# Final layer computed as row outputs in PSUM, batched over tiles, with a batch-major sample layout and a reordered PE step list

A Trainium2 kernel in raw Bass, reviewed for correctness before it was run.

## The reference

~~~python
import numpy as np
import jax
import jax.numpy as jnp
def _softmax(x, axis=-1):
    return jax.nn.softmax(x, axis=axis)
def _gelu(x):
    return jax.nn.gelu(x, approximate=True)
def _silu(x):
    return jax.nn.silu(x)
def _sigmoid(x):
    return jax.nn.sigmoid(x)
def _layernorm(x, axis=-1, eps=1e-05):
    m = jnp.mean(x, axis=axis, keepdims=True)
    v = jnp.var(x, axis=axis, keepdims=True)
    return (x - m) / jnp.sqrt(v + eps)
def _scatter_add(tgt, idx, src, axis=0):
    return tgt.at[idx].add(src)
def _segment_sum(src, seg, n):
    return jax.ops.segment_sum(src, seg, n)
kernel_name = 'mk_dlrm_tower_d1_rec_r8_cc8c44'
def setup_inputs(seed: int=0):
    np.random.seed(seed)
    _w = jnp.asarray
    def _rec_inputs():
        import jax
        import jax.numpy as jnp
        _tk = jax.random.key(seed)
        dense_ctx = jax.random.normal(jax.random.fold_in(_tk, 190), (512, 16), jnp.float32)
        ids = jnp.stack([jax.random.randint(jax.random.fold_in(_tk, 200 + f), (512,), 0, v, jnp.int32) for f, v in enumerate([125000, 12500, 12500, 1250, 1000, 1250, 1000, 1000, 1000, 1250, 1250, 1000, 1000, 1250, 1250, 1000, 1250, 12500, 1250, 1250, 1000, 1000, 1250, 12500, 12500, 12500, 12500])], axis=1)
        tbl_0 = 0.05 * jax.random.normal(jax.random.fold_in(_tk, 500 + 0), (125000, 128), jnp.float32)
        tbl_1 = 0.05 * jax.random.normal(jax.random.fold_in(_tk, 500 + 1), (12500, 128), jnp.float32)
        tbl_2 = 0.05 * jax.random.normal(jax.random.fold_in(_tk, 500 + 2), (12500, 128), jnp.float32)
        tbl_3 = 0.05 * jax.random.normal(jax.random.fold_in(_tk, 500 + 3), (1250, 128), jnp.float32)
        tbl_4 = 0.05 * jax.random.normal(jax.random.fold_in(_tk, 500 + 4), (1000, 128), jnp.float32)
        tbl_5 = 0.05 * jax.random.normal(jax.random.fold_in(_tk, 500 + 5), (1250, 128), jnp.float32)
        tbl_6 = 0.05 * jax.random.normal(jax.random.fold_in(_tk, 500 + 6), (1000, 128), jnp.float32)
        tbl_7 = 0.05 * jax.random.normal(jax.random.fold_in(_tk, 500 + 7), (1000, 128), jnp.float32)
        tbl_8 = 0.05 * jax.random.normal(jax.random.fold_in(_tk, 500 + 8), (1000, 128), jnp.float32)
        tbl_9 = 0.05 * jax.random.normal(jax.random.fold_in(_tk, 500 + 9), (1250, 128), jnp.float32)
        tbl_10 = 0.05 * jax.random.normal(jax.random.fold_in(_tk, 500 + 10), (1250, 128), jnp.float32)
        tbl_11 = 0.05 * jax.random.normal(jax.random.fold_in(_tk, 500 + 11), (1000, 128), jnp.float32)
        tbl_12 = 0.05 * jax.random.normal(jax.random.fold_in(_tk, 500 + 12), (1000, 128), jnp.float32)
        tbl_13 = 0.05 * jax.random.normal(jax.random.fold_in(_tk, 500 + 13), (1250, 128), jnp.float32)
        tbl_14 = 0.05 * jax.random.normal(jax.random.fold_in(_tk, 500 + 14), (1250, 128), jnp.float32)
        tbl_15 = 0.05 * jax.random.normal(jax.random.fold_in(_tk, 500 + 15), (1000, 128), jnp.float32)
        tbl_16 = 0.05 * jax.random.normal(jax.random.fold_in(_tk, 500 + 16), (1250, 128), jnp.float32)
        tbl_17 = 0.05 * jax.random.normal(jax.random.fold_in(_tk, 500 + 17), (12500, 128), jnp.float32)
        tbl_18 = 0.05 * jax.random.normal(jax.random.fold_in(_tk, 500 + 18), (1250, 128), jnp.float32)
        tbl_19 = 0.05 * jax.random.normal(jax.random.fold_in(_tk, 500 + 19), (1250, 128), jnp.float32)
        tbl_20 = 0.05 * jax.random.normal(jax.random.fold_in(_tk, 500 + 20), (1000, 128), jnp.float32)
        tbl_21 = 0.05 * jax.random.normal(jax.random.fold_in(_tk, 500 + 21), (1000, 128), jnp.float32)
        tbl_22 = 0.05 * jax.random.normal(jax.random.fold_in(_tk, 500 + 22), (1250, 128), jnp.float32)
        tbl_23 = 0.05 * jax.random.normal(jax.random.fold_in(_tk, 500 + 23), (12500, 128), jnp.float32)
        tbl_24 = 0.05 * jax.random.normal(jax.random.fold_in(_tk, 500 + 24), (12500, 128), jnp.float32)
        tbl_25 = 0.05 * jax.random.normal(jax.random.fold_in(_tk, 500 + 25), (12500, 128), jnp.float32)
        tbl_26 = 0.05 * jax.random.normal(jax.random.fold_in(_tk, 500 + 26), (12500, 128), jnp.float32)
        _rk = jax.random.fold_in(_tk, 7)
        W_top1 = 0.0521996 * jax.random.normal(jax.random.fold_in(_tk, 801), (367, 512), jnp.float32)
        W_top2 = 0.0441942 * jax.random.normal(jax.random.fold_in(_tk, 802), (512, 256), jnp.float32)
        W_top3 = 0.0625 * jax.random.normal(jax.random.fold_in(_tk, 803), (256, 1), jnp.float32)
        b_top1 = jnp.zeros((512,), jnp.float32)
        b_top2 = jnp.zeros((256,), jnp.float32)
        return (dense_ctx, ids, tbl_0, tbl_1, tbl_2, tbl_3, tbl_4, tbl_5, tbl_6, tbl_7, tbl_8, tbl_9, tbl_10, tbl_11, tbl_12, tbl_13, tbl_14, tbl_15, tbl_16, tbl_17, tbl_18, tbl_19, tbl_20, tbl_21, tbl_22, tbl_23, tbl_24, tbl_25, tbl_26, W_top1, b_top1, W_top2, b_top2, W_top3)
    dense_ctx, ids, tbl_0, tbl_1, tbl_2, tbl_3, tbl_4, tbl_5, tbl_6, tbl_7, tbl_8, tbl_9, tbl_10, tbl_11, tbl_12, tbl_13, tbl_14, tbl_15, tbl_16, tbl_17, tbl_18, tbl_19, tbl_20, tbl_21, tbl_22, tbl_23, tbl_24, tbl_25, tbl_26, W_top1, b_top1, W_top2, b_top2, W_top3 = _rec_inputs()
    def _L0_rec_setup():
        import jax, jax.numpy as jnp
        import numpy as np
        def _tri_indices(num_feas):
            return np.array([i * num_feas + j for j in range(1, num_feas) for i in range(j)], dtype=np.int32)
        key = jax.random.key(seed)
        batch, num_feas, embed_dim = (2048, 27, 128)
        inputs = jax.random.normal(key, (batch, num_feas, embed_dim), dtype=jnp.float32)
        return {'inputs': inputs, 'num_feas': num_feas}
    _L0_rec_all = _L0_rec_setup()
    _L0_rec_in = {k: v for k, v in _L0_rec_all.items() if k in ()}
    del _L0_rec_all
    return {'dense_ctx': dense_ctx, 'ids': ids, 'tbl_0': tbl_0, 'tbl_1': tbl_1, 'tbl_2': tbl_2, 'tbl_3': tbl_3, 'tbl_4': tbl_4, 'tbl_5': tbl_5, 'tbl_6': tbl_6, 'tbl_7': tbl_7, 'tbl_8': tbl_8, 'tbl_9': tbl_9, 'tbl_10': tbl_10, 'tbl_11': tbl_11, 'tbl_12': tbl_12, 'tbl_13': tbl_13, 'tbl_14': tbl_14, 'tbl_15': tbl_15, 'tbl_16': tbl_16, 'tbl_17': tbl_17, 'tbl_18': tbl_18, 'tbl_19': tbl_19, 'tbl_20': tbl_20, 'tbl_21': tbl_21, 'tbl_22': tbl_22, 'tbl_23': tbl_23, 'tbl_24': tbl_24, 'tbl_25': tbl_25, 'tbl_26': tbl_26, 'W_top1': W_top1, 'b_top1': b_top1, 'W_top2': W_top2, 'b_top2': b_top2, 'W_top3': W_top3}
def reference(dense_ctx, ids, tbl_0, tbl_1, tbl_2, tbl_3, tbl_4, tbl_5, tbl_6, tbl_7, tbl_8, tbl_9, tbl_10, tbl_11, tbl_12, tbl_13, tbl_14, tbl_15, tbl_16, tbl_17, tbl_18, tbl_19, tbl_20, tbl_21, tbl_22, tbl_23, tbl_24, tbl_25, tbl_26, W_top1, b_top1, W_top2, b_top2, W_top3):
    import jax
    import jax.numpy as jnp
    def _L0_rec_ref(inputs, num_feas):
        import jax, jax.numpy as jnp
        import numpy as np
        def _tri_indices(num_feas):
            return np.array([i * num_feas + j for j in range(1, num_feas) for i in range(j)], dtype=np.int32)
        dot = jnp.einsum('bnd,bmd->bnm', inputs, inputs)
        idx = jnp.asarray(_tri_indices(num_feas))
        flat = dot.reshape(inputs.shape[0], num_feas * num_feas)
        return flat[:, idx]
    e = jnp.stack([tbl_0[ids[:, 0]], tbl_1[ids[:, 1]], tbl_2[ids[:, 2]], tbl_3[ids[:, 3]], tbl_4[ids[:, 4]], tbl_5[ids[:, 5]], tbl_6[ids[:, 6]], tbl_7[ids[:, 7]], tbl_8[ids[:, 8]], tbl_9[ids[:, 9]], tbl_10[ids[:, 10]], tbl_11[ids[:, 11]], tbl_12[ids[:, 12]], tbl_13[ids[:, 13]], tbl_14[ids[:, 14]], tbl_15[ids[:, 15]], tbl_16[ids[:, 16]], tbl_17[ids[:, 17]], tbl_18[ids[:, 18]], tbl_19[ids[:, 19]], tbl_20[ids[:, 20]], tbl_21[ids[:, 21]], tbl_22[ids[:, 22]], tbl_23[ids[:, 23]], tbl_24[ids[:, 24]], tbl_25[ids[:, 25]], tbl_26[ids[:, 26]]], axis=1)
    z = _L0_rec_ref(e, 27)
    z = z.reshape(z.shape[0], -1)
    h = jnp.concatenate([z, dense_ctx], axis=1)
    h = jnp.maximum(h @ W_top1 + b_top1, 0.0)
    h = jnp.maximum(h @ W_top2 + b_top2, 0.0)
    y = h @ W_top3
    return y
_drawn_inputs = setup_inputs
def setup_inputs(seed=0):
    import zlib
    import numpy as np
    out = dict(_drawn_inputs(seed))
    spreads = {'b_top1': (0.0, 0.1), 'b_top2': (0.0, 0.1)}
    factors = {}
    for name, (base, spread) in spreads.items():
        noise = np.random.default_rng([zlib.crc32(name.encode()), seed]).standard_normal(out[name].shape)
        drawn = base * np.exp(spread * noise) if base else spread * noise
        out[name] = jnp.asarray(drawn.astype(out[name].dtype))
    for name, factor in factors.items():
        out[name] = (out[name] * factor).astype(out[name].dtype)
    return out
~~~

## The kernel before

This version passed the check below.

~~~python
from contextlib import ExitStack
import numpy as np
import concourse.bass as bass
from concourse import mybir
F32 = mybir.dt.float32
F32R = mybir.dt.float32r
I32 = mybir.dt.int32
ALU = mybir.AluOpType
ACT = mybir.ActivationFunctionType
P = 128
QUAD = 32
QUADS = P // QUAD
LOOKED_UP_TABLES = [4, 6, 3, 7, 8, 5, 11, 12, 9, 15, 20, 21]
PLACES = [f for f in range(27) if f not in LOOKED_UP_TABLES] + LOOKED_UP_TABLES
LOOKED_UP = [*range(27 - len(LOOKED_UP_TABLES), 27)]
ROWS_K = 125
def runs(features):
    out = []
    for n, f in enumerate(features):
        if out and out[-1][1] + out[-1][2] == f:
            out[-1][2] += 1
        else:
            out.append([n, f, 1])
    return out
SLOTS = 7
MOVED_SLOTS = 3
K_SLOTS = SLOTS - MOVED_SLOTS
SHORT = QUADS * MOVED_SLOTS - 2
GAP = QUAD - SHORT
def laid_w1(W1, pair_rows):
    n_out, CTX_ROWS = W1.shape[1], (W1.shape[0] - len(pair_rows)) // 2
    laid = np.zeros((P, K_SLOTS, n_out), W1.dtype)
    row = 0
    for j in range(1, len(PLACES)):
        a, q = divmod(j + 1, QUADS)
        at = QUAD * q + (GAP if a < MOVED_SLOTS else 0)
        laid[at:at + j, a if a < MOVED_SLOTS else a - MOVED_SLOTS] = W1[pair_rows[row:row + j]]
        row += j
    for q in range(2):
        laid[QUAD * q + GAP:QUAD * q + GAP + CTX_ROWS, 0] = W1[row:row + CTX_ROWS]
        row += CTX_ROWS
    return laid.reshape(P, -1)
def build_tower(nc, ids, ids_looked_up, dense_ctx_t, tables, W1, b1, W2, b2, W3, out):
    batch, FEATS = ids.shape
    D = tables[0].shape[1]
    TILES = batch // P
    CTX = dense_ctx_t.shape[0]
    H1, H2 = W2.shape
    H1C, H2C = H1 // P, H2 // P
    assert SLOTS == (FEATS - 1 + 1) // QUADS + 1
    UNMOVED = K_SLOTS - 1
    assert QUADS * 2 * MOVED_SLOTS - 2 <= GAP
    FIRST_SLOT = [1, 1, 0, 0]
    CTX_ROWS = CTX // 2
    assert CTX_ROWS <= SHORT
    gathered_features = [f for f in range(FEATS) if f not in LOOKED_UP]
    FGROUPS = [gathered_features[n:n + 4] for n in range(0, len(gathered_features), 4)]
    NFG = len(FGROUPS)
    def group(t, g):
        return FGROUPS[g]
    def rows_gathered(t, g):
        return 16 * sum(len(group(i, g)) for i in range(t + 1))
    NK = len(LOOKED_UP)
    assert NFG == 4
    CHS = [tables[f].shape[0] // ROWS_K for f in LOOKED_UP]
    SIZES = sorted(set(CHS))
    SPRAY = 120
    EMB_RING = 3
    RING = 3
    EARLY = 2
    WARM = 4
    FILL = 2
    DVE_CHS = [ch - 1 for ch in CHS]
    SG = QUADS
    HALF = 2
    UNITS = 2
    GROUPS = P // SG // UNITS
    COLS = FEATS - 1
    WIDTH = HALF * COLS
    ROWS = QUAD * (HALF - 1) + COLS
    PITCH = HALF * QUAD
    assert WIDTH <= PITCH and GROUPS * PITCH * 4 <= 2 * 2048
    with ExitStack() as ctx:
        def sb(name, shape, dt=F32):
            return ctx.enter_context(nc.sbuf_tensor(name, shape, dt))
        def pb(name, shape):
            return ctx.enter_context(nc.psum_tensor(name, shape, F32))
        def sem(name):
            return ctx.enter_context(nc.semaphore(name))
        ids_sb = sb("ids_sb", [P, TILES, FEATS], I32)
        emb = sb("emb", [P, EMB_RING, sum(map(len, FGROUPS)), D])
        embT = sb("embT", [P, TILES, P, QUAD])
        table = sb("table", [P, RING, SIZES[-1], D])
        id_rows_r = sb("id_rows_r", [P, batch], F32R)
        pick = sb("pick", [P, NK], F32R)
        idrel = sb("idrel", [P, 2, batch])
        hi = sb("hi", [P, 2, SIZES[-1], D], F32R)
        lo = sb("lo", [P, 2, SIZES[-1], D], F32R)
        onehot = sb("onehot", [P, 2, SIZES[-1] * batch], F32R)
        base_i = sb("base_i", [P, 2], I32)
        base_f = sb("base_f", [P, 2])
        pairs = sb("pairs", [P, 2, SLOTS, P])
        w1_sb = sb("w1_sb", [P, K_SLOTS, H1])
        w2_sb = sb("w2_sb", [P, H1C, H2])
        w3_sb = sb("w3_sb", [P, H2C])
        b1_sb = sb("b1_sb", [P, H1C])
        b2_sb = sb("b2_sb", [P, H2C])
        h1T = sb("h1T", [P, 2, H1C, P])
        h2T = sb("h2T", [P, 2, H2C, P])
        y_sb = sb("y_sb", [P, TILES])
        ident = sb("ident", [P, P])
        blank = sb("blank", [P, P])
        warm = sb("warm", [P, 1])
        chunk = sb("chunk", [P, 2])
        near = sb("near", [P, batch])
        id_rows = sb("id_rows", [P, batch], I32)
        tr_ps = pb("tr_ps", [P, 2, 4, P])
        gram_ps = pb("gram_ps", [P, UNITS, GROUPS * PITCH])
        acc = pb("acc", [P, 2, 4 * P])
        ids_loaded = sem("ids_loaded")
        first_part_loaded = sem("first_part_loaded")
        table_loaded = [sem(f"table_loaded{r}") for r in range(RING)]
        gathered = [sem(f"gathered{g}") for g in range(NFG)]
        pads_zeroed = sem("pads_zeroed")
        blank_ready = sem("blank_ready")
        ident_zero = sem("ident_zero")
        ident_ready = sem("ident_ready")
        base_i_ready = sem("base_i_ready")
        base_f_ready = sem("base_f_ready")
        first_idrel_ready = sem("first_idrel_ready")
        idrel_ready = sem("idrel_ready")
        near_ready = sem("near_ready")
        chunk_ready = sem("chunk_ready")
        weights_loaded = sem("weights_loaded")
        w1_loaded = sem("w1_loaded")
        onehot_by_dve = sem("onehot_by_dve")
        onehot_by_act = sem("onehot_by_act")
        id_rows_loaded = sem("id_rows_loaded")
        id_rows_zeroed = sem("id_rows_zeroed")
        id_rows_ready = sem("id_rows_ready")
        pick_ready = sem("pick_ready")
        ids_spread = sem("ids_spread")
        hi_ready = sem("hi_ready")
        lo_ready = sem("lo_ready")
        looked_up = sem("looked_up")
        vectors_out = sem("vectors_out")
        transposed = sem("transposed")
        embT_by = [sem("embT_by_dve"), sem("embT_by_act")]
        gram_done = sem("gram_done")
        pairs_by_dve = sem("pairs_by_dve")
        pairs_by_act = sem("pairs_by_act")
        rows_moved = [sem("rows_moved0"), sem("rows_moved1")]
        pairs_zeroed = sem("pairs_zeroed")
        ctx_loaded = sem("ctx_loaded")
        h1_done = sem("h1_done")
        relu1_by_act = sem("relu1_by_act")
        relu1_by_dve = sem("relu1_by_dve")
        h2_done = sem("h2_done")
        relu2_by_act = sem("relu2_by_act")
        relu2_by_dve = sem("relu2_by_dve")
        y_done = sem("y_done")
        y_copied = sem("y_copied")
        stored = sem("stored")
        ORDER = [(t, g) for t in range(TILES) for g in range(NFG)]
        AT_LOOKUP = {2: ORDER[0], 4: ORDER[1], 5: ORDER[2], 7: ORDER[3], 8: ORDER[4], 9: ORDER[5], 10: ORDER[6]}
        def tr(t, groups):
            return [("transposes", t, g) for g in groups if (t, g) in ORDER[len(AT_LOOKUP):]]
        STEPS = tr(1, [3]) + [("gram", 0, 0), ("gram", 0, 1), ("gram", 1, 0)] + tr(2, [0]) + [("gram", 1, 1)] + tr(2, [1])
        STEPS += [("h1", 0, None)] + tr(2, [2, 3]) + [("h2", 0, None), ("gram", 2, 0), ("y", 0, None), ("gram", 2, 1)]
        STEPS += tr(3, [0]) + [("h1", 1, None)] + tr(3, [1, 2]) + [("h2", 1, None)] + tr(3, [3]) + [("y", 1, None)]
        t = TILES - 1
        STEPS += [("gram", t, 0), ("gram", t, 1), ("h1", t - 1, None), ("h1 unmoved slot", t, None), ("h2", t - 1, None),
                  ("h1", t, None), ("y", t - 1, None), ("h2", t, None), ("y", t, None)]
        MOVES = QUADS
        def parts(k):
            return [slice(0, CHS[k] // 2), slice(CHS[k] // 2, CHS[k])] if k < EARLY else [slice(0, CHS[k])]
        def parts_to(k):
            return k + min(k, EARLY)
        def one_hot(k, c):
            return onehot[0:ROWS_K, k % 2, batch * c:batch * (c + 1)]
        def spread_ps(k):
            return gram_ps[:, k % 2, 0:batch]
        def own(k):
            n = SIZES.index(CHS[k])
            return slice(n, n + 1)
        def tr_index(t, g):
            return t * NFG + g
        LAST = TILES - 1
        Y_AT = 3 * P
        def h1_ps(t, n):
            return acc[:, n // 2, P * (n % 2):P * (n % 2 + 1)] if t < LAST else gram_ps[:, n // 2, batch * (n % 2):batch * (n % 2) + P]
        def h2_ps(t, m):
            return tr_ps[:, m, 0, :] if t == LAST - 1 else acc[:, m, 2 * P:3 * P]
        def y_ps(t):
            return acc[:, 0, Y_AT + t:Y_AT + t + 1] if t < LAST - 1 else gram_ps[:, 0, t:t + 1]
        def h1_read(t, n):
            return H1C * t + (n + 1 if t == LAST else 2 * (n // 2 + 1))
        block = ctx.enter_context(nc.Block())
        @block.sync
        def _(sp):
            def load_table(k):
                f, r = LOOKED_UP[k], k % RING
                if k == EARLY:
                    sp.wait_ge(table_loaded[0], 16 * 2)
                if k >= RING:
                    sp.wait_ge(lo_ready, parts_to(k - RING + 1))
                src = tables[f].rearrange("(p c) d -> p c d", c=CHS[k])
                for n, c in enumerate(parts(k) if k == 0 else [slice(0, CHS[k])]):
                    landed = first_part_loaded if k == 0 and n == 0 else table_loaded[r]
                    sp.dma_start(table[0:SPRAY, r, c, :], src[0:SPRAY, c, :]).then_inc(landed, 16)
                    sp.dma_start(table[SPRAY:ROWS_K, r, c, :], src[SPRAY:, c, :]).then_inc(landed, 16)
            sp.dma_start(ids_sb[:, :, :], ids.rearrange("(p t) f -> p t f", t=TILES)).then_inc(ids_loaded, 16)
            for k in range(RING):
                load_table(k)
            def load_context(t):
                for q in range(2):
                    sp.dma_start(pairs[QUAD * q:QUAD * q + CTX_ROWS, t % 2, 0, :],
                                 dense_ctx_t[CTX_ROWS * q:CTX_ROWS * (q + 1), t, :]).then_inc(ctx_loaded, 16)
            sp.dma_start(b1_sb[:, :], b1).then_inc(weights_loaded, 16)
            sp.dma_start(b2_sb[:, :], b2).then_inc(weights_loaded, 16)
            sp.dma_start(w3_sb[:, :], W3).then_inc(weights_loaded, 16)
            for k in range(RING, NK):
                load_table(k)
            sp.dma_start(w1_sb[:, :, :], W1.rearrange("p (a n) -> p a n", a=K_SLOTS)).then_inc(w1_loaded, 16)
            sp.dma_start(w2_sb[:, :, :], W2.rearrange("(c k) n -> k c n", k=P)).then_inc(weights_loaded, 16)
            sp.wait_ge(pairs_zeroed, 1)
            load_context(0)
            load_context(1)
            for t in range(TILES):
                sp.wait_ge(ctx_loaded, 16 * 2 * min(t + 2, TILES))
                for q in range(QUADS):
                    sp.wait_ge(pairs_by_dve, QUADS * (UNITS * (t + 1) - 1) + q + 1)
                    sp.wait_ge(pairs_by_act, QUADS * (UNITS * (t + 1) - 1) + q + 1)
                    sp.dma_start(pairs[QUAD * q + GAP:QUAD * (q + 1), t % 2, MOVED_SLOTS:2 * MOVED_SLOTS, :],
                                 pairs[QUAD * q:QUAD * q + SHORT, t % 2, 0:MOVED_SLOTS, :]).then_inc(rows_moved[t % 2], 16)
                if t + 2 < TILES:
                    sp.wait_ge(rows_moved[t % 2], 16 * MOVES * (t // 2 + 1))
                    load_context(t + 2)
            sp.wait_ge(y_copied, 2)
            sp.dma_start(out.rearrange("(p t) o -> p (t o)", t=TILES), y_sb[:, :]).then_inc(stored, 16)
            sp.wait_ge(stored, 16)
        @block.gpsimd
        def _(pool):
            for n, ch in enumerate(SIZES):
                nc.gpsimd.iota(base_i[:, n:n + 1], pattern=[[0, 1]], base=0,
                               channel_multiplier=-ch).then_inc(base_i_ready, 1)
            nc.gpsimd.memset(ident[:, :], 0.0).then_inc(ident_zero, 1)
            pool.wait_ge(ident_zero, 1)
            nc.gpsimd.affine_select(out=ident[:, :], in_=ident[:, :], compare_op=ALU.not_equal, fill=1.0,
                                    base=0, pattern=[[-1, P]], channel_multiplier=1).then_inc(ident_ready, 1)
            pool.wait_ge(ids_loaded, 16)
            for t in range(TILES):
                for g in range(NFG):
                    if t > 0:
                        pool.wait_ge(gathered[g], rows_gathered(t - 1, g))
                    if t >= EMB_RING:
                        pool.wait_ge(transposed, tr_index(t - EMB_RING, g) + 1)
                    for f in group(t, g):
                        pool.indirect_dma_start(emb[:, t % EMB_RING, gathered_features.index(f), :], None, tables[f],
                                                bass.IndirectOffsetOnAxis(ids_sb[:, t, f:f + 1], 0),
                                                ).then_inc(gathered[g], 16)
        @block.tensor
        def _(pe):
            def transposes(t, g):
                n = tr_index(t, g)
                pe.wait_ge(gathered[g], rows_gathered(t, g))
                if n >= 2:
                    pe.wait_ge(embT_by[n % 2], n // 2)
                first = sum(map(len, FGROUPS[:g]))
                for k in range(len(group(t, g))):
                    last = nc.tensor.transpose(tr_ps[:, n % 2, k, :], emb[:, t % EMB_RING, first + k, :], ident[:, :])
                last.then_inc(transposed, 1)
            def spread_ids(k):
                if k == 2:
                    pe.wait_ge(first_idrel_ready, 1)
                if k >= 3:
                    pe.wait_ge(idrel_ready, k - 2)
                nc.tensor.matmul(spread_ps(k), pick[:, k:k + 1].broadcast_to([P, P]), id_rows_r[:, :],
                                 start=True, stop=True).then_inc(ids_spread, 1)
            def look_up(k):
                b = k % 2
                if k >= 2:
                    pe.wait_ge(vectors_out, k - 1)
                def high(c):
                    for n, part in enumerate(parts(k)):
                        if c == part.start:
                            pe.wait_ge(hi_ready, parts_to(k) + n + 1)
                    if c < DVE_CHS[k]:
                        pe.wait_ge(onehot_by_dve, sum(DVE_CHS[:k]) + c + 1)
                    else:
                        pe.wait_ge(onehot_by_act, k + 1)
                    return nc.tensor.matmul(acc[:, b, 0:batch], hi[0:ROWS_K, b, c, :], one_hot(k, c),
                                            start=(c == 0), stop=False)
                def low(c):
                    for n, part in enumerate(parts(k)):
                        if c == part.start:
                            pe.wait_ge(lo_ready, parts_to(k) + n + 1)
                    return nc.tensor.matmul(acc[:, b, 0:batch], lo[0:ROWS_K, b, c, :], one_hot(k, c),
                                            start=False, stop=(c == CHS[k] - 1))
                for part in (parts(k) if k == 0 else [slice(0, CHS[k])]):
                    for c in range(part.start, part.stop):
                        high(c)
                    for c in range(part.start, part.stop):
                        last = low(c)
                last.then_inc(looked_up, 1)
            def gram(t, n):
                if n == 0:
                    if t == 0:
                        pe.wait_ge(vectors_out, NK)
                    if t == 1:
                        pe.wait_ge(vectors_out, NK + 1)
                    pe.wait_ge(pads_zeroed, t + 1)
                    count = tr_index(t + 1, 0)
                    pe.wait_ge(embT_by[0], -(-count // 2))
                    pe.wait_ge(embT_by[1], count // 2)
                if t > 0:
                    pe.wait_ge(pairs_by_dve, QUADS * (UNITS * (t - 1) + n + 1))
                    pe.wait_ge(pairs_by_act, QUADS * (UNITS * (t - 1) + n + 1))
                vectors = embT[:, t, :, :].rearrange("d p f -> d (p f)")
                for g in range(GROUPS):
                    for s in range(0, SG, HALF):
                        p0 = SG * (GROUPS * n + g) + s
                        last = nc.tensor.matmul(gram_ps[QUAD * s:QUAD * s + ROWS, n, PITCH * g:PITCH * g + WIDTH],
                                                vectors[:, QUAD * p0:QUAD * p0 + ROWS], embT[:, t, p0:p0 + HALF, 1:FEATS],
                                                start=True, stop=True)
                last.then_inc(gram_done, 1)
            def h1(t, slots):
                pe.wait_ge(pairs_by_dve, QUADS * UNITS * (t + 1))
                pe.wait_ge(pairs_by_act, QUADS * UNITS * (t + 1))
                pe.wait_ge(w1_loaded, 16)
                for n in range(H1C):
                    for a in slots:
                        if n == 0 and a == 0:
                            pe.wait_ge(rows_moved[t % 2], 16 * MOVES * (t // 2 + 1))
                        last = nc.tensor.matmul(h1_ps(t, n),
                                                w1_sb[:, a, P * n:P * (n + 1)], pairs[:, t % 2, a + MOVED_SLOTS, :],
                                                start=(a == UNMOVED), stop=(a == UNMOVED - 1))
                    if a == UNMOVED - 1:
                        last.then_inc(h1_done, 1)
            def h2(t):
                pe.wait_ge(weights_loaded, 16 * 4)
                if t == LAST:
                    pe.wait_ge(relu1_by_act, 2 * t)
                    pe.wait_ge(relu1_by_dve, 2 * t)
                if t < LAST - 1:
                    pe.wait_ge(relu1_by_act, 2 * t + 2)
                for m in range(H2C):
                    for c in range(H1C):
                        if m == 0:
                            pe.wait_ge(relu1_by_act if c < 2 else relu1_by_dve, 2 * t + c % 2 + 1)
                        last = nc.tensor.matmul(h2_ps(t, m), w2_sb[:, c, P * m:P * (m + 1)], h1T[:, t % 2, c, :],
                                                start=(c == 0), stop=(c == H1C - 1))
                    last.then_inc(h2_done, 1)
            def y(t):
                if t == LAST - 1:
                    pe.wait_ge(relu1_by_act, 2 * TILES)
                for m in range(H2C):
                    pe.wait_ge((relu2_by_act, relu2_by_dve)[m], t + 1)
                    last = nc.tensor.matmul(y_ps(t), h2T[:, t % 2, m, :], w3_sb[:, m:m + 1],
                                            start=(m == 0), stop=(m == H2C - 1))
                last.then_inc(y_done, 1)
            pe.wait_ge(blank_ready, 1)
            for _ in range(WARM):
                nc.tensor.matmul(tr_ps[:, 1, 0, :], blank[:, :], blank[:, :], start=True, stop=True)
            nc.tensor.matmul(tr_ps[:, 1, 0, 0:P // 2], blank[:, :], blank[:, 0:P // 2], start=True, stop=True)
            pe.wait_ge(ident_ready, 1)
            pe.wait_ge(pick_ready, 1)
            pe.wait_ge(id_rows_ready, 1)
            spread_ids(0)
            spread_ids(1)
            for _ in range(FILL):
                nc.tensor.matmul(tr_ps[:, 1, 0, :], blank[:, :], blank[:, :], start=True, stop=True)
            nc.tensor.matmul(tr_ps[:, 1, 0, 0:P // 2], blank[:, :], blank[:, 0:P // 2], start=True, stop=True)
            for k in range(NK):
                if k in AT_LOOKUP:
                    transposes(*AT_LOOKUP[k])
                look_up(k)
                if k + 2 < NK:
                    spread_ids(k + 2)
            for kind, t, arg in STEPS:
                if kind == "transposes":
                    transposes(t, arg)
                elif kind == "gram":
                    gram(t, arg)
                elif kind == "h1 unmoved slot":
                    h1(t, [UNMOVED])
                elif kind == "h1":
                    h1(t, range(UNMOVED) if t == LAST else [UNMOVED, *range(UNMOVED)])
                elif kind == "h2":
                    h2(t)
                elif kind == "y":
                    y(t)
        def move_pairs(copy, t, n, q, quarters):
            a = FIRST_SLOT[q]
            for s in quarters:
                col = COLS * (s % HALF) + QUADS * a + q - 2
                c0 = (P // SG) * s + GROUPS * n
                src = gram_ps[QUAD * s:QUAD * s + FEATS - 1, n, :].rearrange("r (g c) -> r c g", c=PITCH)
                last = copy(pairs[QUAD * q:QUAD * q + FEATS - 1, t % 2, a:SLOTS, c0:c0 + GROUPS],
                            src[:, col:col + QUADS * (SLOTS - 1 - a) + 1:QUADS, :])
            return last
        def move_vectors(copy, t, g):
            for k, f, n in runs(group(t, g)):
                last = copy(embT[:, t, :, f:f + n],
                            tr_ps[:, tr_index(t, g) % 2, k:k + n, :].rearrange("d f p -> d p f"))
            return last
        @block.vector
        def _(dve):
            def transposes(t, g):
                if tr_index(t, g) % 2 == 0:
                    dve.wait_ge(transposed, tr_index(t, g) + 1)
                    move_vectors(nc.vector.tensor_copy, t, g).then_inc(embT_by[0], 1)
            nc.vector.memset(blank[:, :], 0.0).then_inc(blank_ready, 1)
            for n, ch in enumerate(SIZES):
                nc.vector.memset(chunk[:, n:n + 1], -float(ch - 1)).then_inc(chunk_ready, 1)
            nc.vector.memset(id_rows_r[:, :].bitcast(F32), 0.0).then_inc(id_rows_zeroed, 1)
            dve.wait_ge(base_i_ready, 2)
            nc.vector.tensor_copy(base_f[:, :], base_i[:, :]).then_inc(base_f_ready, 1)
            dve.wait_ge(ident_ready, 1)
            nc.vector.tensor_copy(pick[:, :], ident[:, 0:NK]).then_inc(pick_ready, 1)
            nc.vector.memset(embT[:, 0, :, FEATS:QUAD], 0.0).then_inc(pads_zeroed, 1)
            dve.wait_ge(id_rows_loaded, 16)
            dve.wait_ge(id_rows_zeroed, 1)
            nc.vector.tensor_copy(id_rows_r[0:NK, :], id_rows[0:NK]).then_inc(id_rows_ready, 1)
            dve.wait_ge(base_f_ready, 1)
            dve.wait_ge(ids_spread, 1)
            nc.vector.tensor_scalar(idrel[0:ROWS_K, 0, 0:batch], spread_ps(0)[0:ROWS_K, :], base_f[0:ROWS_K, own(0)], None,
                                    ALU.add).then_inc(first_idrel_ready, 1)
            for k in range(NK):
                r, b = k % RING, k % 2
                if k == 0:
                    dve.wait_ge(first_idrel_ready, 1)
                else:
                    dve.wait_ge(idrel_ready, k)
                if k >= 2:
                    dve.wait_ge(looked_up, k - 1)
                made = 0
                for n, c in enumerate(parts(k)):
                    upto = min(c.stop, DVE_CHS[k]) if k == 0 else DVE_CHS[k]
                    for one in range(made, upto):
                        nc.vector.tensor_scalar(one_hot(k, one), idrel[0:ROWS_K, b, 0:batch], float(one), None,
                                                ALU.is_equal).then_inc(onehot_by_dve, 1)
                    made = upto
                    dve.wait_ge(hi_ready, parts_to(k) + n + 1)
                    for c0 in range(c.start, c.stop, 2):
                        two = slice(c0, c0 + 2)
                        last = nc.vector.tensor_tensor(lo[0:ROWS_K, b, two, :], table[0:ROWS_K, r, two, :],
                                                       hi[0:ROWS_K, b, two, :], ALU.subtract)
                    last.then_inc(lo_ready, 1)
                if k - 1 in AT_LOOKUP:
                    transposes(*AT_LOOKUP[k - 1])
            if NK - 1 in AT_LOOKUP:
                transposes(*AT_LOOKUP[NK - 1])
            nc.vector.memset(pairs[:, :, 0, :], 0.0)
            nc.vector.memset(pairs[:, :, SLOTS - 1, :], 0.0).then_inc(pairs_zeroed, 1)
            for t in range(1, TILES):
                nc.vector.memset(embT[:, t, :, FEATS:QUAD], 0.0).then_inc(pads_zeroed, 1)
            for kind, t, arg in STEPS:
                if kind == "transposes":
                    transposes(t, arg)
                elif kind == "gram":
                    if t >= 2 and arg == 0:
                        dve.wait_ge(h1_done, H1C * (t - 1))
                    if t == 0 and arg == 0:
                        dve.wait_ge(pairs_zeroed, 1)
                    dve.wait_ge(gram_done, UNITS * t + arg + 1)
                    for q in range(QUADS):
                        move_pairs(nc.vector.tensor_copy, t, arg, q, (0, 1)).then_inc(pairs_by_dve, 1)
                elif kind == "h1":
                    dve.wait_ge(weights_loaded, 16 * 4)
                    for n in (2, 3):
                        dve.wait_ge(h1_done, h1_read(t, n))
                        nc.vector.tensor_scalar(h1T[:, t % 2, n, :], h1_ps(t, n), b1_sb[:, n:n + 1], 0.0,
                                                ALU.add, ALU.max).then_inc(relu1_by_dve, 1)
                elif kind == "h2":
                    dve.wait_ge(h2_done, 2 * t + 2)
                    nc.vector.tensor_scalar(h2T[:, t % 2, 1, :], h2_ps(t, 1), b2_sb[:, 1:2], 0.0,
                                            ALU.add, ALU.max).then_inc(relu2_by_dve, 1)
            dve.wait_ge(y_done, TILES)
            nc.vector.tensor_copy(y_sb[:, LAST - 1:TILES], gram_ps[:, 0, LAST - 1:TILES]).then_inc(y_copied, 1)
        @block.scalar
        def _(act):
            def transposes(t, g):
                if tr_index(t, g) % 2 == 1:
                    act.wait_ge(transposed, tr_index(t, g) + 1)
                    move_vectors(nc.scalar.copy, t, g).then_inc(embT_by[1], 1)
            def vectors(k):
                act.wait_ge(looked_up, k + 1)
                src = acc[:, k % 2, 0:batch].rearrange("d (t p) -> d t p", p=P)
                for tiles in ([slice(0, TILES)] if k < NK - 1 else [slice(0, 1), slice(1, TILES)]):
                    nc.scalar.copy(embT[:, tiles, :, LOOKED_UP[k]], src[:, tiles, :]).then_inc(vectors_out, 1)
            act.dma_start(id_rows[0:NK], ids_looked_up).then_inc(id_rows_loaded, 16)
            act.wait_ge(chunk_ready, 2)
            nc.scalar.activation(warm[:, :], chunk[:, 0:1], ACT.Square)
            act.wait_ge(base_f_ready, 1)
            for k in range(NK):
                r, b = k % RING, k % 2
                if k >= 2:
                    act.wait_ge(looked_up, k - 1)
                if k >= 1:
                    act.wait_ge(ids_spread, k + 1)
                    nc.scalar.activation(idrel[0:ROWS_K, b, 0:batch], spread_ps(k)[0:ROWS_K, :],
                                         ACT.Identity, bias=base_f[0:ROWS_K, own(k)]).then_inc(idrel_ready, 1)
                for n, c in enumerate(parts(k)):
                    if k == 0 and n == 0:
                        act.wait_ge(first_part_loaded, 16 * 2)
                    else:
                        act.wait_ge(table_loaded[r], 16 * 2 * (k // RING + 1))
                    nc.scalar.copy(hi[0:ROWS_K, b, c, :], table[0:ROWS_K, r, c, :]).then_inc(hi_ready, 1)
                    if n == 0:
                        if k == 0:
                            act.wait_ge(first_idrel_ready, 1)
                        else:
                            act.wait_ge(idrel_ready, k)
                        nc.scalar.activation(near[0:ROWS_K, 0:batch], idrel[0:ROWS_K, b, 0:batch], ACT.Square,
                                             bias=chunk[0:ROWS_K, own(k)]).then_inc(near_ready, 1)
                    if n == (0 if k == 0 else len(parts(k)) - 1):
                        act.wait_ge(near_ready, k + 1)
                        nc.scalar.activation(one_hot(k, CHS[k] - 1), near[0:ROWS_K, 0:batch], ACT.Relu,
                                             bias=1.0, scale=-1.0).then_inc(onehot_by_act, 1)
                if k >= 1:
                    vectors(k - 1)
                if k - 1 in AT_LOOKUP:
                    transposes(*AT_LOOKUP[k - 1])
            if NK - 1 in AT_LOOKUP:
                transposes(*AT_LOOKUP[NK - 1])
            vectors(NK - 1)
            for kind, t, arg in STEPS:
                if kind == "transposes":
                    transposes(t, arg)
                elif kind == "gram":
                    if t >= 2 and arg == 0:
                        act.wait_ge(h1_done, H1C * (t - 1))
                    if t == 0 and arg == 0:
                        act.wait_ge(pairs_zeroed, 1)
                    act.wait_ge(gram_done, UNITS * t + arg + 1)
                    for q in range(QUADS):
                        move_pairs(nc.scalar.copy, t, arg, q, (2, 3)).then_inc(pairs_by_act, 1)
                elif kind == "h1":
                    act.wait_ge(weights_loaded, 16 * 4)
                    for n in (0, 1):
                        act.wait_ge(h1_done, h1_read(t, n))
                        nc.scalar.activation(h1T[:, t % 2, n, :], h1_ps(t, n), ACT.Relu,
                                             bias=b1_sb[:, n:n + 1]).then_inc(relu1_by_act, 1)
                elif kind == "h2":
                    act.wait_ge(h2_done, 2 * t + 1)
                    nc.scalar.activation(h2T[:, t % 2, 0, :], h2_ps(t, 0), ACT.Relu,
                                         bias=b2_sb[:, 0:1]).then_inc(relu2_by_act, 1)
            act.wait_ge(y_done, LAST - 1)
            nc.scalar.copy(y_sb[:, 0:LAST - 1], acc[:, 0, Y_AT:Y_AT + LAST - 1]).then_inc(y_copied, 1)
def kernel(**inputs):
    import numpy as np
    import concourse.bacc as bacc
    from concourse.bass_utils import run_bass_kernel_spmd
    ids, ctx = inputs["ids"][:, PLACES], inputs["dense_ctx"]
    tiles = ids.shape[0] // P
    by_group = ids.reshape(QUADS, P // QUADS, tiles, -1).transpose(1, 0, 2, 3).reshape(P, tiles, -1)
    places = [(PLACES[i], PLACES[j]) for j in range(len(PLACES)) for i in range(j)]
    pair_rows = [max(ij) * (max(ij) - 1) // 2 + min(ij) for ij in places]
    laid = {
        "ids": by_group.reshape(ids.shape),
        "ids_looked_up": by_group[:, :, LOOKED_UP].transpose(2, 1, 0).reshape(-1, ids.shape[0]),
        "ctx_t": ctx.reshape(P, tiles, -1).transpose(2, 1, 0),
        "W1": laid_w1(inputs["W_top1"], pair_rows),
        "b1": inputs["b_top1"].reshape(-1, P).T,
        "W2": inputs["W_top2"],
        "b2": inputs["b_top2"].reshape(-1, P).T,
        "W3": inputs["W_top3"].reshape(-1, P).T,
    }
    feats = ids.shape[1]
    for f in range(feats):
        laid[f"tbl_{f}"] = inputs[f"tbl_{PLACES[f]}"]
    nc = bacc.Bacc("TRN2", target_bir_lowering=False, num_devices=1)
    arrays, aps = {}, {}
    for name, a in laid.items():
        a = np.ascontiguousarray(a)
        arrays[f"in_{name}"] = a
        aps[name] = nc.dram_tensor(f"in_{name}", a.shape, mybir.dt.from_np(a.dtype), kind="ExternalInput").ap()
    out = nc.dram_tensor("out_y", (ids.shape[0], 1), F32, kind="ExternalOutput").ap()
    build_tower(nc, aps["ids"], aps["ids_looked_up"], aps["ctx_t"], [aps[f"tbl_{f}"] for f in range(feats)],
                aps["W1"], aps["b1"], aps["W2"], aps["b2"], aps["W3"], out)
    r = run_bass_kernel_spmd(nc, [arrays], core_ids=[0])
    return r.results[0]["out_y"]
~~~

## The change

The last matmul is turned round: `w3_sb` becomes the stationary operand and `h2T` the moving one, so each tile's 128 results form one PSUM row. The first three tiles' outputs are computed together late in the program, in separate quadrants of one `tr_ps` bank; the last tile's row goes to the other bank. Samples are laid out as tile times 128 plus lane, so `y_sb` is one contiguous row stored by two DMAs, the first of which can leave early. With the early `y` steps gone, transposes are interleaved between the gram halves.

~~~diff
--- before.py
+++ after.py
@@ -105,10 +105,10 @@
         w3_sb = sb("w3_sb", [P, H2C])
         b1_sb = sb("b1_sb", [P, H1C])
         b2_sb = sb("b2_sb", [P, H2C])
         h1T = sb("h1T", [P, 2, H1C, P])
-        h2T = sb("h2T", [P, 2, H2C, P])
-        y_sb = sb("y_sb", [P, TILES])
+        h2T = sb("h2T", [P, TILES, H2C, P])
+        y_sb = sb("y_sb", [1, batch])
         ident = sb("ident", [P, P])
         blank = sb("blank", [P, P])
         warm = sb("warm", [P, 1])
         chunk = sb("chunk", [P, 2])
@@ -158,17 +158,18 @@
         h2_done = sem("h2_done")
         relu2_by_act = sem("relu2_by_act")
         relu2_by_dve = sem("relu2_by_dve")
         y_done = sem("y_done")
-        y_copied = sem("y_copied")
+        y_copied_by_act = sem("y_copied_by_act")
+        y_copied_by_dve = sem("y_copied_by_dve")
         stored = sem("stored")
         ORDER = [(t, g) for t in range(TILES) for g in range(NFG)]
         AT_LOOKUP = {2: ORDER[0], 4: ORDER[1], 5: ORDER[2], 7: ORDER[3], 8: ORDER[4], 9: ORDER[5], 10: ORDER[6]}
         def tr(t, groups):
             return [("transposes", t, g) for g in groups if (t, g) in ORDER[len(AT_LOOKUP):]]
-        STEPS = tr(1, [3]) + [("gram", 0, 0), ("gram", 0, 1), ("gram", 1, 0)] + tr(2, [0]) + [("gram", 1, 1)] + tr(2, [1])
-        STEPS += [("h1", 0, None)] + tr(2, [2, 3]) + [("h2", 0, None), ("gram", 2, 0), ("y", 0, None), ("gram", 2, 1)]
-        STEPS += tr(3, [0]) + [("h1", 1, None)] + tr(3, [1, 2]) + [("h2", 1, None)] + tr(3, [3]) + [("y", 1, None)]
+        STEPS = tr(1, [3]) + [("gram", 0, 0), ("gram", 0, 1)] + tr(2, [0]) + [("gram", 1, 0)] + tr(2, [1]) + [("gram", 1, 1)]
+        STEPS += tr(2, [2]) + [("h1", 0, None)] + tr(2, [3]) + [("h2", 0, None), ("gram", 2, 0)] + tr(3, [0]) + [("gram", 2, 1)]
+        STEPS += [("h1", 1, None)] + tr(3, [1, 2]) + [("h2", 1, None)] + tr(3, [3])
         t = TILES - 1
         STEPS += [("gram", t, 0), ("gram", t, 1), ("h1", t - 1, None), ("h1 unmoved slot", t, None), ("h2", t - 1, None),
                   ("h1", t, None), ("y", t - 1, None), ("h2", t, None), ("y", t, None)]
         MOVES = QUADS
@@ -185,15 +186,14 @@
             return slice(n, n + 1)
         def tr_index(t, g):
             return t * NFG + g
         LAST = TILES - 1
-        Y_AT = 3 * P
         def h1_ps(t, n):
             return acc[:, n // 2, P * (n % 2):P * (n % 2 + 1)] if t < LAST else gram_ps[:, n // 2, batch * (n % 2):batch * (n % 2) + P]
         def h2_ps(t, m):
             return tr_ps[:, m, 0, :] if t == LAST - 1 else acc[:, m, 2 * P:3 * P]
         def y_ps(t):
-            return acc[:, 0, Y_AT + t:Y_AT + t + 1] if t < LAST - 1 else gram_ps[:, 0, t:t + 1]
+            return tr_ps[QUAD * t:QUAD * t + 1, 0 if t < LAST else 1, 1, :]
         def h1_read(t, n):
             return H1C * t + (n + 1 if t == LAST else 2 * (n // 2 + 1))
         block = ctx.enter_context(nc.Block())
         @block.sync
@@ -235,11 +235,14 @@
                                  pairs[QUAD * q:QUAD * q + SHORT, t % 2, 0:MOVED_SLOTS, :]).then_inc(rows_moved[t % 2], 16)
                 if t + 2 < TILES:
                     sp.wait_ge(rows_moved[t % 2], 16 * MOVES * (t // 2 + 1))
                     load_context(t + 2)
-            sp.wait_ge(y_copied, 2)
-            sp.dma_start(out.rearrange("(p t) o -> p (t o)", t=TILES), y_sb[:, :]).then_inc(stored, 16)
-            sp.wait_ge(stored, 16)
+            y_out = out.rearrange("n o -> o n")
+            sp.wait_ge(y_copied_by_act, 1)
+            sp.dma_start(y_out[:, 0:P * LAST], y_sb[:, 0:P * LAST]).then_inc(stored, 16)
+            sp.wait_ge(y_copied_by_dve, 1)
+            sp.dma_start(y_out[:, P * LAST:], y_sb[:, P * LAST:]).then_inc(stored, 16)
+            sp.wait_ge(stored, 16 * 2)
         @block.gpsimd
         def _(pool):
             for n, ch in enumerate(SIZES):
                 nc.gpsimd.iota(base_i[:, n:n + 1], pattern=[[0, 1]], base=0,
@@ -344,21 +347,22 @@
                     pe.wait_ge(relu1_by_dve, 2 * t)
                 if t < LAST - 1:
                     pe.wait_ge(relu1_by_act, 2 * t + 2)
                 for m in range(H2C):
+                    if t > 0:
+                        pe.wait_ge((relu2_by_act, relu2_by_dve)[m], t)
                     for c in range(H1C):
                         if m == 0:
                             pe.wait_ge(relu1_by_act if c < 2 else relu1_by_dve, 2 * t + c % 2 + 1)
                         last = nc.tensor.matmul(h2_ps(t, m), w2_sb[:, c, P * m:P * (m + 1)], h1T[:, t % 2, c, :],
                                                 start=(c == 0), stop=(c == H1C - 1))
                     last.then_inc(h2_done, 1)
-            def y(t):
-                if t == LAST - 1:
-                    pe.wait_ge(relu1_by_act, 2 * TILES)
+            def y(tiles):
                 for m in range(H2C):
-                    pe.wait_ge((relu2_by_act, relu2_by_dve)[m], t + 1)
-                    last = nc.tensor.matmul(y_ps(t), h2T[:, t % 2, m, :], w3_sb[:, m:m + 1],
-                                            start=(m == 0), stop=(m == H2C - 1))
+                    pe.wait_ge((relu2_by_act, relu2_by_dve)[m], tiles[-1] + 1)
+                    for t in tiles:
+                        last = nc.tensor.matmul(y_ps(t), w3_sb[:, m:m + 1], h2T[:, t, m, :],
+                                                start=(m == 0), stop=(m == H2C - 1))
                 last.then_inc(y_done, 1)
             pe.wait_ge(blank_ready, 1)
             for _ in range(WARM):
                 nc.tensor.matmul(tr_ps[:, 1, 0, :], blank[:, :], blank[:, :], start=True, stop=True)
@@ -388,9 +392,9 @@
                     h1(t, range(UNMOVED) if t == LAST else [UNMOVED, *range(UNMOVED)])
                 elif kind == "h2":
                     h2(t)
                 elif kind == "y":
-                    y(t)
+                    y([t] if t == LAST else range(LAST))
         def move_pairs(copy, t, n, q, quarters):
             a = FIRST_SLOT[q]
             for s in quarters:
                 col = COLS * (s % HALF) + QUADS * a + q - 2
@@ -473,12 +477,12 @@
                         nc.vector.tensor_scalar(h1T[:, t % 2, n, :], h1_ps(t, n), b1_sb[:, n:n + 1], 0.0,
                                                 ALU.add, ALU.max).then_inc(relu1_by_dve, 1)
                 elif kind == "h2":
                     dve.wait_ge(h2_done, 2 * t + 2)
-                    nc.vector.tensor_scalar(h2T[:, t % 2, 1, :], h2_ps(t, 1), b2_sb[:, 1:2], 0.0,
+                    nc.vector.tensor_scalar(h2T[:, t, 1, :], h2_ps(t, 1), b2_sb[:, 1:2], 0.0,
                                             ALU.add, ALU.max).then_inc(relu2_by_dve, 1)
-            dve.wait_ge(y_done, TILES)
-            nc.vector.tensor_copy(y_sb[:, LAST - 1:TILES], gram_ps[:, 0, LAST - 1:TILES]).then_inc(y_copied, 1)
+            dve.wait_ge(y_done, 2)
+            nc.vector.tensor_copy(y_sb[:, P * LAST:], y_ps(LAST)).then_inc(y_copied_by_dve, 1)
         @block.scalar
         def _(act):
             def transposes(t, g):
                 if tr_index(t, g) % 2 == 1:
@@ -543,25 +547,28 @@
                         nc.scalar.activation(h1T[:, t % 2, n, :], h1_ps(t, n), ACT.Relu,
                                              bias=b1_sb[:, n:n + 1]).then_inc(relu1_by_act, 1)
                 elif kind == "h2":
                     act.wait_ge(h2_done, 2 * t + 1)
-                    nc.scalar.activation(h2T[:, t % 2, 0, :], h2_ps(t, 0), ACT.Relu,
+                    nc.scalar.activation(h2T[:, t, 0, :], h2_ps(t, 0), ACT.Relu,
                                          bias=b2_sb[:, 0:1]).then_inc(relu2_by_act, 1)
-            act.wait_ge(y_done, LAST - 1)
-            nc.scalar.copy(y_sb[:, 0:LAST - 1], acc[:, 0, Y_AT:Y_AT + LAST - 1]).then_inc(y_copied, 1)
+                elif kind == "y" and t < LAST:
+                    act.wait_ge(y_done, 1)
+                    for i in range(LAST):
+                        last = nc.scalar.copy(y_sb[:, P * i:P * (i + 1)], y_ps(i))
+                    last.then_inc(y_copied_by_act, 1)
 def kernel(**inputs):
     import numpy as np
     import concourse.bacc as bacc
     from concourse.bass_utils import run_bass_kernel_spmd
     ids, ctx = inputs["ids"][:, PLACES], inputs["dense_ctx"]
     tiles = ids.shape[0] // P
-    by_group = ids.reshape(QUADS, P // QUADS, tiles, -1).transpose(1, 0, 2, 3).reshape(P, tiles, -1)
+    by_group = ids.reshape(tiles, QUADS, P // QUADS, -1).transpose(2, 1, 0, 3).reshape(P, tiles, -1)
     places = [(PLACES[i], PLACES[j]) for j in range(len(PLACES)) for i in range(j)]
     pair_rows = [max(ij) * (max(ij) - 1) // 2 + min(ij) for ij in places]
     laid = {
         "ids": by_group.reshape(ids.shape),
         "ids_looked_up": by_group[:, :, LOOKED_UP].transpose(2, 1, 0).reshape(-1, ids.shape[0]),
-        "ctx_t": ctx.reshape(P, tiles, -1).transpose(2, 1, 0),
+        "ctx_t": ctx.reshape(tiles, P, -1).transpose(2, 0, 1),
         "W1": laid_w1(inputs["W_top1"], pair_rows),
         "b1": inputs["b_top1"].reshape(-1, P).T,
         "W2": inputs["W_top2"],
         "b2": inputs["b_top2"].reshape(-1, P).T,
~~~

## The check

The check is the build for the chip, then a run in the instruction-level simulator with its race detector on. The run must end, and the outputs must be finite and agree with the reference within bounds. The ways it can end:

A. it passes
B. a data race: two accesses to the same memory (SBUF, PSUM or DRAM) that nothing orders, a PSUM bank conflict among them
C. a semaphore race: a wait that different increments can meet, or an increment or clear that is not ordered with a wait and can change what the wait sees
D. deadlock or hang: instructions wait on each other for ever, whether the build finds the cycle, the simulator stops, or the run times out
E. NaN or inf turns up in an output or on the way
F. wrong values: finite, but they differ from the reference by more than the check allows
G. a read of memory that was never written or still holds another tile's data, or an access out of bounds
H. the build refuses the kernel: no space, an operand or instruction that the hardware rules do not allow, or a check of the builder such as low-precision accumulation
I. the chip stops the program with an error

## The review, before the run

**Layout.** `ids.reshape(tiles, QUADS, P // QUADS, -1).transpose(2, 1, 0, 3)` puts sample 128t + 32q + r at gather position 4r + q. `move_pairs` sends that position to column 32s + 16n + g, which is 32q + r. `ctx_t` becomes [16, t, p] with the same p. Row `y_ps(t)` therefore maps to `y_sb[0, 128t + p]`, and `out` is in order.

**Space.** `h2T` grows by 2 KiB and `y_sb` by about 2 KiB per partition. The SBUF total is about 206.9 kB against roughly 213 kB usable. PSUM is unchanged at eight banks.

**Y rows.** Tiles 0 to 2 use quadrants 0, 1 and 2 of `tr_ps` bank 0, with `start=(m == 0)` interleaved over tiles. The Trainium skill's PSUM page says a start clears bits only in the quadrants written, so the three open groups do not disturb each other. Before them PE waits `relu2_by_act` >= 3, so the read of `h2_ps(2, 0)` is over. Tile 3 uses bank 1 after `relu2_by_dve` >= 3 was met. Output start partitions 32 and 96 are new for this kernel's matmuls; the skill's tensor engine page lists both as legal, leaving a small build risk.

**Counts.** `y_done` reaches 1 for the three tiles and 2 for the last; ACT waits 1 and DVE waits 2. `stored` gets 32. `h2T` has a slot per tile and no reuse. Transposes stay in order n = 7..15, so the `embT_by` parities hold. PE, ACT and DVE walk the same `STEPS`, and no cycle was found.

**`acc` banks: the weak place.** `h1_ps` for t < 3 uses columns 0:256 of both `acc` banks. `h2_ps` for t = 0, 1, 3 uses columns 256:384 of the same banks. ACT reads `h2_ps(t, 0)` in bank 0 and DVE reads `h2_ps(t, 1)` in bank 1.

Before the change, `y(0)` stood between `h2(0)` and `h1(1)` and waited for both `relu2` semaphores. It thereby ordered those reads before the next `h1` wrote the banks. `y(1)` did the same for `h1(2)`. Both steps are gone. The replacement, `pe.wait_ge((relu2_by_act, relu2_by_dve)[m], t)`, sits in `h2`, after `h1` has already written the bank.

PE waits between `h2(0)` and the end of `h1(1)`:
- `gram(2,0)`: `embT_by` >= 6 each (n = 10 and 11), and `pairs_by_*` >= 12.
- transposes n = 12: `embT_by[0]` >= 6.
- `gram(2,1)`: `pairs_by_*` >= 16.
- `h1(1)`: `pairs_by_*` >= 16, `w1_loaded`, and `rows_moved[1]` >= 64.

ACT's n = 11 move and both engines' `gram(1,1)` moves precede their `h2(0)` relu in program order. None of these waits therefore covers `relu2` of tile 0. `rows_moved[1]` depends on the pairs of tiles 0 and 1, tile 0's row moves and earlier context loads, none of which waits for a `relu2` semaphore. `h1(1)` writes `acc` banks 0 and 1 unordered with ACT's and DVE's reads of tile 0's `h2_ps`.

For `h1(2)`, `embT_by[1]` >= 8 covers ACT, because n = 15 follows `h2(1)`. `embT_by[0]` >= 8 is n = 14, before `h2(1)`, so DVE's read of bank 1 is uncovered.

The bytes differ and two grams separate the accesses in time, so values should be right. The bank is the same, and the skill's PSUM page requires guarding by bank and quadrant, not by address. The older code does exactly that: `h1_read` holds readers until both halves of a bank are written, and `h2` waits `relu1_by_act` at 2t + 2 before touching bank 0. A detector that works by ordering at bank granularity would report the pair; one that needs overlap in time would not.

**Least trust:** `h1(1)` against the tile 0 `h2_ps` reads in `acc`.

A 28%, B 57%, C 2%, D 2%, E 1%, F 2%, G 1%, H 6%, I 1%

Forecast: B

## The result

The version failed with a data race.

~~~text
PsumBankConflict: PSUM bank conflict (core 0): PE WRITE(acc) and the earlier Activation READ(acc) both use PSUM bank 6, partitions 0-31, and nothing orders them: the earlier instruction is Activation instruction #105 and engine PE is only synchronized with Activation instructions through #104. Two engines may not access one 2048-byte PSUM bank within the same 32-partition quadrant at the same time, reads included and whether or not their bytes overlap (here partitions 0-127 on Activation and 0-127 on PE): the bank is one single-ported RAM per partition and the hardware does not arbitrate. On trn2 the NEFF runs to completion and NRT reports TRAINIUM_NC_ERROR_TYPE_PSUM_COLLISION (NRT_EXEC_COMPLETED_WITH_ERR, code 1004), a colliding read can return corrupted data and a colliding Activation or DVE write is mostly dropped; measured for every pairing of a PE write, an Activation read or write and a DVE read or write in one block, clean across quadrants and across banks. Order the two with a semaphore wait, or put them on different banks. (neuron-cc's scheduler fences such pairs, in a pass concourse does not run; Tile serializes the accesses to each PSUM bank.)
Prior Instruction I-1791 : ACT Activation wait:S[h2_done]>=1 out=[dt.float32@h2T_set:[[1024, 128], [1, 128]]] in=[dt.float32@acc_set+256:[[1024, 128], [1, 128]], dt.float32@b2_sb_set:[[2, 128], [1, 1]], 1, 0] func=ActivationFunctionType.Relu  update:S[relu2_by_act]++1
Current Instruction I-1069 :  PE Matmult wait:S[w1_loaded]>=16 out=[dt.float32@acc_set:[[1024, 128], [1, 128]]] in=[dt.float32@pairs_set+1664:[[1792, 128], [1, 128]], dt.float32@w1_sb_set+1536:[[2048, 128], [1, 128]]] start_tensor_calc=True stop_tensor_calc=False tile_size=(128, 128) tile_position=(0, 0) 
~~~

## The repair

A later version passed the same check. Against the failing version:

~~~diff
--- before.py
+++ after.py
@@ -332,6 +332,8 @@
                 pe.wait_ge(pairs_by_act, QUADS * UNITS * (t + 1))
                 pe.wait_ge(w1_loaded, 16)
                 for n in range(H1C):
+                    if 0 < t < LAST and n % 2 == 0:
+                        pe.wait_ge((relu2_by_act, relu2_by_dve)[n // 2], t)
                     for a in slots:
                         if n == 0 and a == 0:
                             pe.wait_ge(rows_moved[t % 2], 16 * MOVES * (t // 2 + 1))
@@ -348,8 +350,6 @@
                 if t < LAST - 1:
                     pe.wait_ge(relu1_by_act, 2 * t + 2)
                 for m in range(H2C):
-                    if t > 0:
-                        pe.wait_ge((relu2_by_act, relu2_by_dve)[m], t)
                     for c in range(H1C):
                         if m == 0:
                             pe.wait_ge(relu1_by_act if c < 2 else relu1_by_dve, 2 * t + c % 2 + 1)
~~~

## Which parts matter

Each of these was run through the same check:

- only the part of the repair at lines 335 to 335 (from `for a in slots:`) of the failing version: passed the check
- only the part of the repair at lines 351 to 352 (from `if t > 0:`) of the failing version: failed with a data race, as before

## Why

**The pair.** The PE instruction writes `acc_set` at offset 0 and reads `pairs_set+1664`. In `pairs`, 1664 is 13 × 128, which is half 1, slot 6, so `a` is 3, which is `UNMOVED`. `w1_sb_set+1536` is 3 × 512 + 0, so `n` is 0. `h1_ps` uses `acc` only for `t < LAST`, so this is the first matmul of `h1(1)`.

The Activation instruction waits for `h2_done` >= 1, reads `acc_set+256` and writes `h2T_set` at offset 0. That is the relu of `h2_ps(0, 0)` for tile 0. Columns 0:128 and 256:384 do not overlap, but both lie in the first bank of `acc`. `tr_ps` takes two banks and `gram_ps` four, so that bank is PSUM bank 6.

**How the order was lost.** In the older step list, `("y", 0, None)` stood between `h2(0)` and `h1(1)`. Its wait on `(relu2_by_act, relu2_by_dve)[m]` made PE wait for both tile 0 relus before `h1(1)` wrote `acc`. The change joins `y` for tiles 0 to 2 into one late step, so this wait leaves that stretch of code. The new line `pe.wait_ge((relu2_by_act, relu2_by_dve)[m], t)` stands in `h2`. `h2(1)` comes after `h1(1)`, too late for the write reported.

**Why the other waits do not help.** On Activation, the instruction directly before the tile 0 relu is the move for transpose group n = 11. PE learns of that move in `gram(2, 0)`, which waits for `embT_by[1]` >= 6. The later PE waits on `pairs_by_act` go up to 16, and the last of those increments come from `gram(1, 1)`, earlier still on Activation. So PE is known to be past the n = 11 move and no further. This agrees with the message: synchronized through #104, while the reader is #105.

**The repair.** The lines

`if 0 < t < LAST and n % 2 == 0:`
`pe.wait_ge((relu2_by_act, relu2_by_dve)[n // 2], t)`

put the wait before the first write to each bank. At n = 0 PE waits for Activation, the reader of `h2_ps(·, 0)` in the first bank. At n = 2 it waits for DVE, the reader of `h2_ps(·, 1)` in the second. The count `t` means tiles 0 to t − 1 are done. `LAST` is left out because its `h1_ps` is in `gram_ps`. The increments come from the reading instructions themselves, so this is a real order and not a silenced check.

Adding these lines alone passed. Removing the wait from `h2` alone failed as before. The removal is therefore tidying. For tiles 1 and 2 the new `h1` wait asks for the same counts earlier. For the last tile, `y(range(LAST))` has already waited for both semaphores at 3.

**Not settled.** The tool reported one pair. By the code, DVE's read of `h2_ps(0, 1)` before `h1(1)` and of `h2_ps(1, 1)` before `h1(2)` had no order either. `h1(2)` against Activation was covered by `embT_by[1]` >= 8. No run separates the n = 0 wait from the n = 2 wait, or tile 1 from tile 2.

## On a chip

If the two accesses met in time, the tool message says a chip would report a PSUM collision (code 1004) and the read could return corrupted data. By the code, two grams of 32 matmuls each and four transposes stand on PE between `h2(0)` and `h1(1)`, so an overlap is unlikely, but no wait excludes it. No chip run is shown; this rests on the tool message and the code.

## The review in hindsight

The review named the pair that the tool reported and chose the right letter. The deciding step was to ask what the removed `y(0)` step had ordered besides its own data: "It thereby ordered those reads before the next `h1` wrote the banks." It then listed the PE waits between `h2(0)` and the end of `h1(1)`, most with their counts; it left out `pads_zeroed` in `gram(2, 0)` and `gathered[0]` in the transposes, neither of which depends on a `relu2` semaphore. It placed Activation's n = 11 move and both engines' `gram(1, 1)` moves before the tile 0 relu. The replacement wait in `h2` did not mislead it, because it compared its place with the order of `h1` and `h2` in `STEPS`.

It left open whether the detector judges by order or by overlap in time, and the message settles that for order. Its small doubt about the builder refusing output rows that start at partitions 32 and 96 is closed by the repaired version, which keeps those rows and passed.

## What to carry to other kernels

When a step is moved, merged or deleted, list every semaphore wait it contained and find which later accesses relied on that wait, including accesses to other columns of the same PSUM bank. A replacement wait must stand before the other engine's next access to the bank, here the first write of `h1`: for tiles 1 and 2 the same semaphores and counts failed in `h2` and passed in `h1`. To test a claimed order against a reader on Activation or DVE where no drain or barrier stands between the two, take the last increment on a compute instruction of that engine that the writer has waited for, itself or through an increment of another engine that had waited for it, and check whether the reader's instruction lies before or after it on its own engine; this does not carry over to DMAs, which need not complete in issue order.
